# A change to a kernel

A Trainium2 kernel in raw Bass. Each change is traced through the code before it is run; then its result is given, and at the end why.

## The inputs

From the reference program:

~~~python
kernel_name = 'mk_gnn_resnorm_d4_gnn_r16_e42ae9'
~~~

The reference program's inputs, by name, type and shape:

~~~text
x: float32 [6250, 128]
src: int32 [100000]
dst: int32 [100000]
edge_attr_4: float32 [100000, 4]
edge_attr_8: float32 [100000, 8]
node_vec1: float32 [6250, 1]
L0_gnn_w_lin1_s: float32 [32, 32]
L0_gnn_w_lin1_v: float32 [32, 32]
L0_gnn_fc_w1: float32 [8, 64]
L0_gnn_fc_w2: float32 [64, 128]
L0_gnn_w_lin2_s: float32 [64, 32]
L0_gnn_w_lin2_v: float32 [64, 32]
L1_gnn_W0: float32 [128, 256]
L1_gnn_b0: float32 [256]
L1_gnn_W1: float32 [256, 256]
L1_gnn_b1: float32 [256]
L1_gnn_W2: float32 [256, 256]
L1_gnn_b2: float32 [256]
L1_gnn_W3: float32 [256, 128]
L1_gnn_b3: float32 [128]
L1_gnn_a0: float32 [1]
L1_gnn_a1: float32 [1]
L1_gnn_a2: float32 [1]
L1_gnn_g0: float32 [256]
L1_gnn_beta0: float32 [256]
L1_gnn_g1: float32 [256]
L1_gnn_beta1: float32 [256]
L1_gnn_g2: float32 [256]
L1_gnn_beta2: float32 [256]
L2_gnn_W_self: float32 [128, 128]
L2_gnn_b_self: float32 [128]
L2_gnn_W_neigh: float32 [128, 128]
L2_gnn_b_neigh: float32 [128]
L3_gnn_W_src: float32 [128, 128]
L3_gnn_W_dst: float32 [128, 128]
L3_gnn_att_src: float32 [2, 64]
L3_gnn_att_dst: float32 [2, 64]
L3_gnn_bias: float32 [128]
L3_gnn_prelu_w: float32 [128]
~~~

## The kernel

This version passes the check below. Parts that the changes do not touch are left out, as marked.

~~~python
import numpy as np
import concourse.bass as bass
from concourse import mybir
from contextlib import ExitStack
F32 = mybir.dt.float32
I32 = mybir.dt.int32
F16 = mybir.dt.float16
U32 = mybir.dt.uint32
ALU = mybir.AluOpType
ACT = mybir.ActivationFunctionType
AX = mybir.AxisListType
P = 128
# ... lines 13 to 23 left out
G8 = 8
NG = 104
RING = 4
NCH = NG * G8
assert NCH >= (TC * P + NB * (P - 1)) // P
SCG = TC // G8
# ... lines 30 to 44 left out
        self.sem, self.n = sem, 0
class Steps:
    def __init__(self, eng, count):
        self.eng, self.c, self.turn, self.per, self.k = eng, count, None, 0, 0
    def loop(self, turn, per):
        self.turn, self.per, self.k = turn, per, 0
# ... lines 51 to 54 left out
    def __call__(self, ins):
        ins.then_inc(self.c.sem, 1)
        if self.turn is None:
# ... lines 58 to 61 left out
    def reached(self):
        return self.c.n if self.turn is None else self.turn * self.per + (self.c.n + self.k)
    def wait(self, but=0):
        self.eng.wait_ge(self.c.sem, self.reached() - but)
class Chip:
    def __init__(self, nc, ctx):
        self.nc, self.ctx = nc, ctx
        sb = self.sb
        self.ps = ctx.enter_context(nc.psum_tensor("ps", [P, 8, 512], F32))
# ... lines 71 to 86 left out
        self.hot = sb("hot", [P, 2, G8, P])
        self.pay = sb("pay", [P, 2, G8, PW])
        self.iota_c = self.hot[0:64, 0, :, :].rearrange("p j n -> p (j n)")[:, 0:NCH]
        sem = self.sem
# ... lines 91 to 101 left out
        self.mm = sem("chunk_multiplied")
        self.added = sem("chunk_added")
# ... lines 104 to 160 left out
def sort_dve(c, s, dve, k, banks):
# ... lines 162 to 166 left out
    value, ones, total = in_banks(banks[2]), c.ps[:, banks[1], 0:1], in_banks(banks[1])
# ... lines 168 to 208 left out
    st(dve.tensor_scalar(s.ci[:, :], c.ps[:, banks[0], 0:NB], float(P - 1), None, ALU.add)).wait()
# ... lines 210 to 215 left out
    st(dve.tensor_tensor(base[:, :], s.exc[:, :], c.ps[:, banks[1], 0:NB], ALU.add)).wait()
# ... lines 217 to 219 left out
    st(dve.tensor_copy(s.end_t[0:NB, :], c.ps[0:NB, banks[2], 0:1])).wait()
# ... lines 221 to 223 left out
    for i, bank in enumerate((banks[3], banks[0])):
        st(dve.tensor_copy(c.bin_of[k][0:1, i * (NCH // 2):(i + 1) * (NCH // 2)], c.ps[0:1, bank, 0:NCH // 2]))
# ... lines 226 to 256 left out
def sort_pe(c, s, pe, banks):
    pe.wait_ge(s.counted.sem, s.counted.n + 1)
    pe.matmul(c.ps[:, banks[0], 0:NB], c.ones[:, :], s.cnt[:, :], start=True, stop=True)
    pe.matmul(c.ps[:, banks[1], 0:NB], c.upper[:, :], s.cnt[:, :], start=True, stop=True).then_inc(s.summed.sem, 1)
    pe.wait_ge(s.ended.sem, s.ended.n + 1)
    pe.transpose(c.ps[0:NB, banks[2], 0:P], s.inc[:, :], c.ident[:, :]).then_inc(s.turned.sem, 1)
    pe.wait_ge(s.passed.sem, s.passed.n + 1)
    half = NCH // 2
    for i, bank in enumerate((banks[3], banks[0])):
        last = pe.matmul(c.ps[0:1, bank, 0:half], c.ones[0:NT, 0:1], s.past[0:NT, i * half:(i + 1) * half],
# ... lines 267 to 271 left out
def fields(c, s, dve, index, place, of_index, of_place):
# ... lines 273 to 275 left out
    st(dve.tensor_copy(of_place, s.lof[place])).wait()
# ... lines 277 to 365 left out
def groups(eng, total, body, ahead=0, per=2):
# ... lines 367 to 369 left out
    with eng.Fori(1, turns - (ahead > 0)) as i:
        for h in range(per):
            body(i, h)
    if ahead:
# ... lines 374 to 379 left out
def after(i, h, by=1, per=2):
    if h + by < per:
        return i, h + by
    return None if isinstance(i, int) and i == NG // per - 1 else (i + 1, h + by - per)
def first(i):
    return isinstance(i, int) and i == 0
# ... lines 386 to 389 left out
def scatter_dst(c, A, s):
    nc = c.nc
    m = s.m
    n0 = SCG // 2
    def all_groups(eng, body):
        groups(eng, SCG, lambda i, h: body(i, h, G8))
        body(n0, 0, G8)
        body(n0, 1, REST)
    with nc.Block() as block:
        @block.sync
        def _(sp):
            def load(i, h, n):
                q = 2 * i + h
                width = G8 * P if n == G8 else E - SCG * G8 * P
                if not first(i):
# ... lines 405 to 408 left out
        def _(pe):
            def mlp(i, h, n):
                q = 2 * i + h
                pe.wait_ge(m.ea[h].sem, i * 16 + (m.ea[h].n + 16))
                for b in range(2):
                    w = min(512, n * P - 512 * b)
                    if not (first(i) and h == 0):
# ... lines 416 to 418 left out
                for b in range(2):
                    pe.wait_ge(m.silu.sem, q * 2 + (m.silu.n + b + 1))
                    if not (first(i) and h == 0):
# ... lines 422 to 428 left out
            with pe.Fori(SCG // 4, n0) as i:
                mlp(i, 0, G8)
                mlp(i, 1, G8)
            mlp(n0, 0, G8)
            mlp(n0, 1, REST)
# ... lines 434 to 440 left out
            st(dve.tensor_scalar(s.vsrc, s.vsrc, 1.0, None, ALU.add))
        @block.scalar
        def _(act):
            def payload(i, h, n):
                q = 2 * i + h
                for b in range(2):
                    w = min(512, n * P - 512 * b)
                    act.wait_ge(m.h_mm.sem, q * 2 + (m.h_mm.n + b + 1))
                    if not (first(i) and h == 0):
                        act.wait_ge(m.w_mm.sem, q * 2 + (m.w_mm.n + b - 1))
                    nc.scalar.activation(s.hid[:, b, 0:w], c.ps[0:64, b, 0:w], ACT.Silu).then_inc(m.silu.sem, 1)
                if not first(i):
                    act.wait_ge(m.sc[h].sem, i * (16 * G8) + m.sc[h].n)
                nc.scalar.activation(c.pay[:, h, 0:n, EV:EV + 5], s.fld[:, at(q, G8, 0, n), 1:6], ACT.Copy)
                for b in range(2):
                    k = min(4, n - 4 * b)
                    act.wait_ge(m.w_mm.sem, q * 2 + (m.w_mm.n + b + 1))
                    w4 = c.ps[:, 2 + b, :].rearrange("p (j a t u) -> p j a t u", j=4, a=2, t=2)
                    to = c.pay[:, h, 4 * b:4 * b + k, 0:P].rearrange("p j (a t u) -> p j a t u", a=2, t=2)
                    nc.scalar.activation(to[:, :, :, 1, :], w4[:, 0:k, :, 1, :], ACT.Copy)
                    for j in range(k):
                        last = nc.scalar.activation(to[:, j, :, 0, :], w4[:, j, :, 0, :], ACT.Copy,
                                                    scale=s.attr[:, at(q, G8, 4 * b + j, 1), 0])
                    last.then_inc(m.copied.sem, 1)
            act.wait_ge(s.prefilled.sem, s.prefilled.n)
            act.wait_ge(s.attr_loaded.sem, s.attr_loaded.n)
            all_groups(act, payload)
        @block.gpsimd
        def _(pool):
            pool.wait_ge(s.prefilled.sem, s.prefilled.n)
            for q in range(SCG + 1):
                c.hold(pool, m.copied, m.copied.n + 2 * q + 2)
                for j in range(G8 if q < SCG else REST):
                    t = q * G8 + j
                    pool.indirect_dma_start(s.dst_rows, bass.IndirectOffsetOnAxis(ap=s.pos_i[:, t:t + 1], axis=0),
                                            c.pay[:, q % 2, j, :], None).then_inc(m.sc[q % 2].sem, 16)
            pool.wait_ge(m.sc[0].sem, m.sc[0].n + 16 * G8 * (n0 + 1))
            pool.wait_ge(m.sc[1].sem, m.sc[1].n + 16 * (G8 * n0 + REST))
    for x in (m.h_mm, m.silu, m.w_mm, m.copied):
        x.n += 2 * (SCG + 1)
    m.ea[0].n += 16 * (n0 + 1)
    m.ea[1].n += 16 * (n0 + 1)
    end_sort(s)
    m.sc[0].n += 16 * G8 * (n0 + 1)
    m.sc[1].n += 16 * (G8 * n0 + REST)
def keep_src(c, s):
    nc = c.nc
    with nc.Block() as block:
        @block.vector
        def _(dve):
            st = Steps(dve, c.dve)
            st(dve.tensor_copy(s.kept_place, s.pos["src"]))
            st(dve.tensor_copy(s.kept_value, s.vsrc))
def split_src(c, s, dve):
    st = Steps(dve, c.dve)
    st(dve.memset(s.columns[:, :, TC:NCH], 0.0))
    for i, kept in enumerate((s.kept_place, s.kept_value)):
        st(dve.tensor_copy(s.col_i, kept)).wait()
        st(dve.tensor_scalar(s.col_h, s.col_i, 10, None, ALU.arith_shift_right)).wait()
        st(dve.tensor_scalar(s.col_i, s.col_i, 1023, None, ALU.bitwise_and)).wait()
        st(dve.tensor_copy(s.columns[:, 2 * i, 0:TC], s.col_h))
        st(dve.tensor_copy(s.columns[:, 2 * i + 1, 0:TC], s.col_i)).wait()
def join_src(c, s, dve):
    v, st = c.nc.vector, Steps(dve, c.dve)
    st(v.tensor_copy(s.sum_i, s.sums[:, 1, :])).wait()
    st(v.tensor_scalar(s.sum_h, s.sum_i, 8, None, ALU.arith_shift_right))
    st(v.tensor_scalar(s.sum_i, s.sum_i, 255, None, ALU.bitwise_and)).wait()
    st(v.tensor_copy(s.sums[:, 1, :], s.sum_h))
    st(v.tensor_scalar(c.lo["src"][:, :], s.sum_i, -1.0, None, ALU.add)).wait()
    st(v.scalar_tensor_tensor(c.idx["src"][:, :], s.sums[:, 0, :], 4.0, s.sums[:, 1, :], ALU.mult, ALU.add))
def load_bins(c, eng, k, q):
    _, vals = c.nc.values_load_multi_w_load_instructions(
        c.bin_of[k][0:1, at(q, G8, 0, G8)], engines=[eng], min_val=0, max_val=NB - 1,
        skip_runtime_bounds_check_because="the sort makes them from 0 to NB - 1")
    return vals
PLACES = 3
def lay_places(c, act, bank=PLACES):
    act.activation(c.ps[:, bank, 0:P], c.iota[:, :], ACT.Copy).then_inc(c.places_laid.sem, 1)
def wait_places(c, dve):
    dve.wait_ge(c.places_laid.sem, c.places_laid.n + 1)
def one_hot(c, h, places):
    c.nc.vector.tensor_tensor(c.hot[:, h, :, :], c.ps[:, PLACES, 0:P].unsqueeze(1).broadcast_to([P, G8, P]),
                              places.broadcast_to([P, G8, P]), ALU.is_equal).then_inc(c.hot_ready.sem, 1)
def add_chunk(c, dve, q, j, bin_, width, product):
    dve.wait_ge(c.mm.sem, q * G8 + (c.mm.n + j + 1))
    if not (first(q) and j == 0):
        dve.wait_ge(c.added.sem, q * G8 + (c.added.n + j))
    to = c.acc[:, bass.ds(bin_, 1), 0:width]
    c.nc.vector.tensor_tensor(to, to, product, ALU.add).then_inc(c.added.sem, 1)
def end_pass(c, per):
    c.mm.n += NCH
    c.added.n += NCH
    c.hot_ready.n += NG
    c.places_laid.n += 1
    for g in c.gathered[0:per]:
        g.n += 16 * NCH // per
def messages(c, s, table):
    nc = c.nc
    m = s.m
    rows3 = s.all_rows.rearrange("(p j) w -> p j w", p=P)
    rows_of = lambda r: ring_rows(c, r, D)
    ahead = 3
    bank = lambda q, j: (q * G8 + j) % ahead
    scaled_in = lambda b, t, j: c.ps[:, 4 + 2 * b:6 + 2 * b, (j % 4) * 3 * MUL:(j % 4 + 1) * 3 * MUL] if t is None else \
        c.ps[:, 4 + 2 * b + t, 0:4 * 3 * MUL].rearrange("p (j a u) -> p j a u", j=4, a=3)
    plain_in = lambda b: c.ps[:, 4 + 2 * b:6 + 2 * b, 4 * 3 * MUL:4 * 4 * MUL].rearrange("p t (j u) -> p t j u", j=4)
    with nc.Block() as block:
        @block.sync
        def _(sp):
            def load(i, r):
                q = RING * i + r
                if not first(i):
                    c.hold(sp, c.mm, q * G8 + (c.mm.n - (RING - 1) * G8))
                    sp.wait_ge(m.kept.sem, q + (m.kept.n - RING + 1))
                sp.dma_start(s.pay4[:, r, :, :], rows3[:, at(q, G8, 0, G8), :]).then_inc(m.pay[r].sem, 16)
            written_out(NG, load, RING)
        @block.scalar
        def _(act):
            def indices(i, r):
                q = RING * i + r
                act.wait_ge(m.pay[r].sem, i * 16 + (m.pay[r].n + 16))
                nc.scalar.activation(c.idx["dst"][:, at(q, G8, 0, G8)], s.pay4[:, r, :, SRC],
                                     ACT.Copy).then_inc(c.idx_ready.sem, 1)
                nc.scalar.activation(c.lo["dst"][:, at(q, G8, 0, G8)], s.pay4[:, r, :, LO],
                                     ACT.Copy).then_inc(m.kept.sem, 1)
            def scaled(i, r):
                q = RING * i + r
                if after(i, r, 2, RING):
                    indices(*after(i, r, 2, RING))
                act.wait_ge(m.pay[r].sem, i * 16 + (m.pay[r].n + 16))
                for j in range(G8):
                    if j % 4 == 0 and q:
                        act.wait_ge(m.prod.sem, m.prod.n + q * 2 + j // 4 - 1)
                    if j % 4 == 0:
                        w02 = s.pay4[:, r, j:j + 4, 0:P].rearrange("p j (t u) -> p t j u", t=4)[:, 0:4:2, :, :]
                        for t in range(2):
                            nc.scalar.activation(plain_in(j // 4)[:, t, :, :], w02[:, t, :, :], ACT.Copy)
                    w13 = s.pay4[:, r, j, 0:P].rearrange("p (t u) -> p t u", t=4)[:, 1:4:2, :]
                    for a in range(3):
                        to = scaled_in(j // 4, None, j)[:, :, a * MUL:(a + 1) * MUL]
                        last = nc.scalar.activation(to, w13, ACT.Copy,
                                                    scale=s.pay4[:, r, j, EV + a:EV + a + 1])
                    if j % 4 == 3:
                        last.then_inc(m.scaled.sem, 1)
            lay_places(c, nc.scalar)
            indices(0, 0)
            indices(0, 1)
            written_out(NG, scaled, RING)
        @block.gpsimd
        def _(pool):
            def ready(q):
                c.hold(pool, c.idx_ready, c.idx_ready.n + q + 1)
                if q >= RING:
                    c.hold(pool, m.prod, m.prod.n + 2 * (q - RING + 1))
            gather(c, pool, "dst", table, lambda q, j: rows_of(q % RING)[:, j, :], ready)
        @block.vector
        def _(dve):
            def hot(i, r):
                q = RING * i + r
                dve.wait_ge(m.pay[r].sem, i * 16 + (m.pay[r].n + 16))
                if not (first(i) and r < 2):
                    dve.wait_ge(c.mm.sem, q * G8 + (c.mm.n - G8))
                one_hot(c, r % 2, s.pay4[:, r, :, LO:LO + 1])
            def products(i, r, b, step):
                q = RING * i + r
                js = slice(4 * b, 4 * b + 4)
                w = plain_in(b)
                g = rows_of(r)[:, js, :].rearrange("p j (t u) -> p j t u", t=4)
                if step == 0:
                    if b == 0:
                        dve.wait_ge(c.gathered[r].sem, i * (16 * G8) + (c.gathered[r].n + 16 * G8))
                    if not (first(i) and r == 0):
                        dve.wait_ge(c.mm.sem, q * G8 + (c.mm.n + 4 * b + 4 - G8))
                    dve.wait_ge(m.scaled.sem, q * 2 + (m.scaled.n + b + 1))
                    if not (first(q) and b == 0):
                        dve.wait_ge(m.prod.sem, q * 2 + (m.prod.n + b))
                    nc.vector.tensor_tensor(s.dot, scaled_in(b, 1, 0), g[:, :, 1:4, :],
                                            ALU.mult).then_inc(m.dotted.sem, 1)
                elif step == 1:
                    nc.vector.tensor_tensor(s.prod4[:, js, 0, MUL:2 * MUL], w[:, 0, :, :], g[:, :, 0, :], ALU.mult)
                elif step == 2:
                    nc.vector.tensor_tensor(s.prod4[:, js, 1:4, 0:MUL], scaled_in(b, 0, 0),
                                            g[:, :, 0:1, :].broadcast_to([P, 4, 3, MUL]), ALU.mult)
                elif step == 3:
                    nc.vector.tensor_tensor(s.prod4[:, js, 1:4, MUL:2 * MUL],
                                            w[:, 1, :, :].unsqueeze(2).broadcast_to([P, 4, 3, MUL]), g[:, :, 1:4, :], ALU.mult)
                else:
                    dve.wait_ge(m.dotted.sem, q * 2 + (m.dotted.n + b + 1))
                    nc.vector.tensor_reduce(s.prod4[:, js, 0, 0:MUL], s.dot.rearrange("p j a u -> p j u a"),
                                            AX.X, ALU.add).then_inc(m.prod.sem, 1)
            def reduce(i, r):
                q = RING * i + r
                bins = load_bins(c, mybir.EngineType.DVE, "dst", q)
                products(i, r, 1, 0)
                for j in range(4):
                    add_chunk(c, dve, q, j, bins[j], AU, c.ps[:, bank(q, j):bank(q, j) + 1, 0:AU])
                    products(i, r, 1, j + 1)
                if after(i, r, 1, RING):
                    hot(*after(i, r, 1, RING))
                    products(*after(i, r, 1, RING), 0, 0)
                for j in range(4, G8):
                    add_chunk(c, dve, q, j, bins[j], AU, c.ps[:, bank(q, j):bank(q, j) + 1, 0:AU])
                    if after(i, r, 1, RING):
                        products(*after(i, r, 1, RING), 0, j - 3)
            wait_places(c, dve)
            hot(0, 0)
            for step in range(5):
                products(0, 0, 0, step)
            written_out(NG, reduce, RING)
        @block.tensor
        def _(pe):
            def product(i, r):
                q = RING * i + r
                pe.wait_ge(c.hot_ready.sem, q + (c.hot_ready.n + 1))
                for j in range(G8):
                    if j % 4 == 0:
                        pe.wait_ge(m.prod.sem, q * 2 + (m.prod.n + j // 4 + 1))
                    if q or j >= ahead:
                        pe.wait_ge(c.added.sem, q * G8 + (c.added.n + j - ahead + 1))
                    pe.matmul(c.ps[:, bank(q, j), 0:AU], c.hot[:, r % 2, j, :],
                              s.prod[:, j, 0:AU], start=True, stop=True).then_inc(c.mm.sem, 1)
            written_out(NG, product, RING)
    end_pass(c, RING)
    c.idx_ready.n += NG
    for p in m.pay:
        p.n += 16 * (NG // RING)
    m.kept.n += NG
    for x in (m.prod, m.scaled, m.dotted):
        x.n += 2 * NG
def ring_rows(c, r, width):
    return c.rows[:, r % 2, :, (r // 2) * width:(r // 2 + 1) * width]
def gather(c, pool, k, table, to, ready, size=G8, per=RING):
    for q in range(NCH // size):
        ready(q)
        for j in range(size):
            t = q * size + j
            pool.indirect_dma_start(to(q, j), None, table,
                                    bass.IndirectOffsetOnAxis(ap=c.idx[k][:, t:t + 1], axis=0)
                                    ).then_inc(c.gathered[q % per].sem, 16)
LAG = 2
OWN = 132
def row_of(c, s, r, j, used):
    if used <= GW // 2:
        return c.rows[:, r % 2, j, (r // 2) * (GW // 2):(r // 2) * (GW // 2) + used]
    if r < 2:
        return c.rows[:, r, j, 0:used]
    more = c.pay[:, :, :, :].rearrange("p h j w -> p (h j w)") if r == 2 else \
        s.hot_v[:, :, :, :].rearrange("p j a n -> p (j a n)")
    return more[:, j * HID:j * HID + used]
def aggregate(c, s, k, table, width, used, columns=(0, 0), before=None, bins=None):
    nc = c.nc
    n0, per = columns
# ... lines 693 to 700 stand in the diff
        def _(act):
            def value(q, r, j):
                t, z = q * per + j, (r * per + j) % 4
                act.wait_ge(m.column.sem, t + (m.column.n + 1))
                if not (isinstance(q, int) and t < 4):
                    act.wait_ge(m.placed.sem, t + (m.placed.n - 3))
                for i in range(2):
                    last = nc.scalar.activation(s.row_val[:, z, i, :], s.row_hot[:, z, :], ACT.Copy,
                                                scale=s.columns[:, 2 + i, at(q, per, n0 + j, 1)])
                last.then_inc(m.valued.sem, 1)
            def body(i, r):
                for j in range(per):
                    value(RING * i + r, r, j)
            lay_places(c, nc.scalar)
            if bins is not None:
                for k in range(NT):
                    act.wait_ge(m.turned.sem, m.turned.n + k + 1)
                    if k >= 4:
                        act.wait_ge(m.multiplied.sem, m.multiplied.n + k - 3)
                    nc.scalar.activation(s.ut4[:, k % 4, 0:P], c.ps[:, 4 + k % 2, 0:P], ACT.Copy).then_inc(m.back.sem, 1)
            if per:
                written_out(NG, body, RING)
            if per and last_:
                act.wait_ge(m.placed.sem, m.placed.n + NG * per)
                for i in range(2):
                    for b in range(2):
                        last = nc.scalar.activation(s.sums[:, i, b * half:(b + 1) * half],
                                                    c.ps[:, 4 + 2 * i + b, 0:half], ACT.Copy)
                last.then_inc(m.evicted.sem, 1)
        @block.gpsimd
        def _(pool):
            def ready(q):
                if q >= 2 * RING:
                    c.hold(pool, c.mm, c.mm.n + (q - 2 * RING + 1) * half_group)
            to = lambda q, j: row_of(c, s, q // 2 % RING, (q % 2) * half_group + j, used)[:, 0:width]
            gather(c, pool, k, table, to, ready, half_group, 2 * RING)
        @block.vector
        def _(dve):
            if before:
                before(dve)
            def column(q, r, j):
                t, z = q * per + j, (r * per + j) % 4
                if not (isinstance(q, int) and t < 4):
                    dve.wait_ge(m.placed.sem, t + (m.placed.n - 3))
                nc.vector.tensor_scalar(s.col_hot[:, z, :], s.wide, s.columns[:, 1, at(q, per, n0 + j, 1)], None,
                                        ALU.is_equal)
                nc.vector.tensor_scalar(s.row_hot[:, z, :], s.narrow, s.columns[:, 0, at(q, per, n0 + j, 1)], None,
                                        ALU.is_equal).then_inc(m.column.sem, 1)
            def hot(i, r):
                q = RING * i + r
                if not (first(i) and r < 2):
                    dve.wait_ge(c.mm.sem, q * G8 + (c.mm.n - G8))
                one_hot(c, r % 2, c.lo[k][:, at(q, G8, 0, G8)].unsqueeze(2))
            def own(k):
                dve.wait_ge(m.multiplied.sem, m.multiplied.n + k + 1)
                nc.vector.tensor_tensor(c.acc[:, k, OWN:OWN + D], c.ps[:, 6 + k % 2, 0:D], s.bself[:, :],
                                        ALU.add).then_inc(m.taken.sem, 1)
            def penalties():
                st = Steps(dve, c.dve)
                dve.wait_ge(m.sent.sem, m.sent.n + 32)
                st(nc.vector.tensor_copy(s.bin_all[:, :], s.bin_i[:, :]))
                st(nc.vector.memset(s.new_bin[:, :], 1.0)).wait()
                st(nc.vector.tensor_tensor(s.new_bin[:, 1:NCH], s.bin_all[:, 1:NCH], s.bin_all[:, 0:NCH - 1],
                                           ALU.not_equal)).wait()
                st(nc.vector.tensor_scalar(s.new_bin[:, :], s.new_bin[:, :], NEG, None, ALU.mult))
            def reduce(i, r):
                q = RING * i + r
                numbers = load_bins(c, mybir.EngineType.DVE, k, q)
# ... lines 769 to 775 stand in the diff
                    own(q // 2 - 1)
                if bins is not None and q == 9:
                    penalties()
            wait_places(c, dve)
            hot(0, 0)
            written_out(NG, reduce, RING)
        @block.tensor
        def _(pe):
            def place(t, r, opens=False, ends=False):
                pe.wait_ge(m.valued.sem, t + (m.valued.n + 1))
                for i in range(2):
                    for b in range(2):
                        last = pe.matmul(c.ps[:, 4 + 2 * i + b, 0:half], s.row_val[:, r, i, :],
                                         s.col_hot[:, r, b * half:(b + 1) * half], start=opens, stop=ends)
                last.then_inc(m.placed.sem, 1)
            def turn(k):
                if k >= 2:
                    pe.wait_ge(m.back.sem, m.back.n + k - 1)
                pe.transpose(c.ps[:, 4 + k % 2, 0:P], c.x[:, k, :], c.ident[:, :]).then_inc(m.turned.sem, 1)
            def multiply(k):
                pe.wait_ge(m.back.sem, m.back.n + k + 1)
                if k >= 2:
                    pe.wait_ge(m.taken.sem, m.taken.n + k - 1)
                pe.matmul(c.ps[:, 6 + k % 2, 0:D], s.ut4[:, k % 4, 0:P], s.wself[:, :], start=True,
                          stop=True).then_inc(m.multiplied.sem, 1)
            def product(i, r):
                q = RING * i + r
                if bins is not None and q < 2 * NT:
                    turn(q // 2) if q % 2 == 0 else multiply(q // 2)
                pe.wait_ge(c.hot_ready.sem, q + (c.hot_ready.n + 1))
                for j in range(G8):
# ... lines 807 to 823 stand in the diff
                sp.dma_start(bins, c.bin_of["dst"][:, :]).then_inc(m.sent.sem, 16)
                sp.wait_ge(m.sent.sem, m.sent.n + 16)
                sp.dma_start(s.bin_i[:, :], bins[0, :].partition_broadcast(P)).then_inc(m.sent.sem, 16)
                sp.wait_ge(m.sent.sem, m.sent.n + 32)
    end_pass(c, 2 * RING)
    if bins is not None:
        for x in (m.turned, m.back, m.multiplied, m.taken):
            x.n += NT
        m.sent.n += 32
    if per:
        for x in (m.column, m.valued, m.placed):
            x.n += NG * per
        m.evicted.n += last_
def node_product(c, s, feed, parts, part_width, products, steps, take):
    nc = c.nc
    m = s.m
    def tiles_of(eng, body):
        body(0)
        with eng.Fori(1, NB // 2 - 1) as i:
            body(i)
        body(NB // 2 - 1)
    last_ = lambda i: isinstance(i, int) and i == NB // 2 - 1
    with nc.Block() as block:
        @block.scalar
        def _(act):
            def fill(k, slot, free):
                if free:
                    act.wait_ge(m.turned.sem, k + (m.turned.n - 1))
                feed(k, slot).then_inc(m.fed.sem, 1)
            def body(i):
                if first(i):
                    fill(0, 0, False)
                    fill(1, 1, False)
                for slot in range(2):
                    k = 2 * i + slot
                    act.wait_ge(m.turned.sem, k + (m.turned.n + 1))
                    if not first(i):
                        act.wait_ge(m.multiplied.sem, k + (m.multiplied.n - 1))
                    nc.scalar.activation(s.ut[0:part_width, slot, 0:parts * P], c.ps[0:part_width, slot, 0:parts * P],
                                         ACT.Copy).then_inc(m.back.sem, 1)
                    if not last_(i):
                        fill(k + 2, slot, True)
            tiles_of(act, body)
        @block.tensor
        def _(pe):
            def turn(k, slot, free):
                if free:
                    pe.wait_ge(m.back.sem, k + (m.back.n - 1))
                c.hold(pe, m.fed, k + (m.fed.n + 1))
                for a in range(parts):
                    last = pe.transpose(c.ps[0:part_width, slot, a * P:(a + 1) * P],
                                        s.u[:, slot, a * part_width:(a + 1) * part_width], c.ident[:, :])
                last.then_inc(m.turned.sem, 1)
            def body(i):
                if first(i):
                    turn(0, 0, False)
                for slot in range(2):
                    k = 2 * i + slot
                    if not (last_(i) and slot == 1):
                        turn(k + 1, 1 - slot, not (first(i) and slot == 0))
                    pe.wait_ge(m.back.sem, k + (m.back.n + 1))
                    if not first(i):
                        pe.wait_ge(m.taken.sem, k + (m.taken.n - 1))
                    for a, w, lo, hi, start, stop in products:
                        last = pe.matmul(c.ps[:, 2 + slot, lo:hi], s.ut[0:part_width, slot, a * P:(a + 1) * P], w,
                                         start=start, stop=stop)
                    last.then_inc(m.multiplied.sem, 1)
            tiles_of(pe, body)
        @block.vector
        def _(dve):
            st = Steps(dve, c.dve)
            def body(i):
                st.loop(i, 2 * steps)
                for slot in range(2):
                    k = 2 * i + slot
                    dve.wait_ge(m.multiplied.sem, k + (m.multiplied.n + 1))
                    take(st, k, 2 + slot).then_inc(m.taken.sem, 1)
                assert st.k == st.per, (st.k, st.per)
            tiles_of(dve, body)
            st.end(NB // 2)
# ... lines 904 to 927 left out
def root(c, s, to, src, bias, width=None):
# ... lines 929 to 946 left out
def normalise(c, s, self_term=False, clear=False, table=None, out=None):
    nc = c.nc
    root(c, s, c.rstd[:, :], c.mv[:, :, 1], c.eps[:, 0:1], D)
    with nc.Block() as block:
# ... lines 951 to 964 left out
        def _(sp):
            for g in range(NSEG):
                sp.wait_ge(s.m.part.sem, s.m.part.n + g + 1)
                src = seg(c.acc, g)[:, :, 0:D] if self_term else seg(c.x, g)
                if out is None:
# ... lines 970 to 977 left out
            sp.wait_ge(c.store.sem, c.store.n + 16 * (NSEG + (out is not None)))
    s.m.part.n += NSEG
    c.store.n += 16 * (NSEG + (out is not None))
# ... lines 981 to 1008 left out
def turn_tiles(c, s, pe, of, parts, weights, width, slots, apart=False):
# ... lines 1010 to 1035 left out
def cut_moments(c, s, st, g, width, sign=1.0):
# ... lines 1037 to 1169 left out
def message_glue(c, s, table):
# ... lines 1171 to 1173 left out
    with nc.Block() as block:
# ... lines 1175 to 1195 left out
        def _(dve):
# ... lines 1197 to 1209 left out
            for k in range(NT):
# ... lines 1211 to 1214 left out
                bank = 2 + k % 2
                dve.wait_ge(m.multiplied.sem, m.multiplied.n + k + 1)
                v.tensor_tensor(node(k)[:, 0:MUL], node(k)[:, 0:MUL], c.ps[:, bank, 0:MUL], ALU.add)
                vec = node(k)[:, MUL:D].rearrange("p (u i) -> p i u", i=3)
                v.tensor_tensor(vec, vec, c.ps[:, bank, MUL:D].rearrange("p (i u) -> p i u", i=3),
# ... lines 1220 to 1340 left out
    width = D + HEADS
# ... lines 1342 to 1565 left out
def attend(c, s, table):
# ... lines 1567 to 1569 left out
    width = HEADS * HW
    half = NCH // 2
    places = 7
    bank = lambda j: (5, 6, 4)[j % 3]
    listed_in = lambda a, b: (6, 4, 0, 1)[2 * a + b]
    weight8 = c.ps[:, 4, 64:64 + HEADS * G8].rearrange("p (j a) -> p j a", j=G8)
    nxt = lambda i, r, by=1: after(i, r, by, RING)
    hot_of = lambda r: c.hot[:, r, :, :] if r < 2 else s.hot_more[:, r - 2, :, :]
    heads = lambda ap: ap.rearrange("p j (h u) -> p j h u", h=HEADS)
    with nc.Block() as block:
        @block.scalar
        def _(act):
            def masked(i, r, b):
# ... lines 1583 to 1589 left out
                if not first(q):
# ... lines 1591 to 1630 left out
            written_out(NG, body, RING)
# ... lines 1632 to 1638 left out
        def _(dve):
            st = Steps(dve, c.dve)
            def hot(i, r):
                q = RING * i + r
                if not first(i):
                    dve.wait_ge(c.mm.sem, q * G8 + (c.mm.n - (RING - 1) * G8))
# ... lines 1645 to 1657 left out
            def running_max(i, r, step):
# ... lines 1659 to 1662 left out
                if step == 0:
# ... lines 1664 to 1667 left out
                elif step == 1:
# ... lines 1669 to 1671 left out
                elif step == 2:
                    st(nc.vector.tensor_tensor(ou[:, 0], ou[:, 0], ad, ALU.add))
                elif step == 3:
                    st(nc.vector.scalar_tensor_tensor(ou, ou, SLOPE, ou, ALU.mult, ALU.max))
                else:
                    st(nc.vector.tensor_copy(s.nt8[:, :, 2:4], ou[:, 1]))
                    if not first(q):
# ... lines 1679 to 1697 left out
            def add(q, r, j, bin_):
                if j == 0:
                    dve.wait_ge(m.factored.sem, q + (m.factored.n + 1))
                dve.wait_ge(c.mm.sem, q * G8 + (c.mm.n + j + 1))
                for a in range(HEADS):
                    if not (first(q) and j == 0):
                        dve.wait_ge(c.added.sem, q * 2 * G8 + (c.added.n + 2 * j + a - 1))
                    to = c.acc[:, bass.ds(bin_, 1), a * HW:(a + 1) * HW].rearrange("p n u -> p (n u)")
                    nc.vector.scalar_tensor_tensor(to, to, s.factor[:, r % 2, j, a:a + 1],
                                                   c.ps[:, bank(j), a * HW:(a + 1) * HW],
                                                   ALU.mult, ALU.add).then_inc(c.added.sem, 1)
            def body(i, r):
# ... lines 1710 to 1712 left out
                if nxt(i, r, 2):
                    hot(*nxt(i, r, 2))
# ... lines 1715 to 1720 left out
                bins = load_bins(c, mybir.EngineType.DVE, "dst", q)
                for j in range(G8):
                    if nxt(i, r) and j < 5:
                        running_max(*nxt(i, r), j)
                    add(q, r, j, bins[j])
            wait_places(c, dve)
            hot(0, 0)
# ... lines 1728 to 1733 left out
            for step in range(5):
                running_max(0, 0, step)
            hot(0, 1)
            written_out(NG, body, RING)
            assert st.k == 11 * RING - 8
            st.c.n += (NG // RING) * 11 * RING - 8
        @block.tensor
        def _(pe):
            def turn(i, r, j):
                q = RING * i + r
                if j == 0:
                    pe.wait_ge(c.hot_ready.sem, q + (c.hot_ready.n + 1))
                    if not first(q):
# ... lines 1747 to 1751 left out
            def flip(i, r):
                q = RING * i + r
                for b in range(4):
                    pe.wait_ge(m.scaled.sem, q * 4 + (m.scaled.n + b + 1))
                    if not (first(q) and b < 2):
# ... lines 1757 to 1770 left out
            def product(i, r):
# ... lines 1772 to 1776 left out
                for j in range(G8):
                    before = j - 3 if j >= 3 else (-2, -1, -3)[j]
                    if q or before >= 0:
                        pe.wait_ge(c.added.sem, q * 2 * G8 + (c.added.n + 2 * before + 2))
                    pe.matmul(c.ps[:, bank(j), 0:width], hot_of(r)[:, j, :], s.wt[:, j, :],
                              start=True, stop=True).then_inc(c.mm.sem, 1)
                    if nxt(i, r, 2):
                        turn(*nxt(i, r, 2), j)
                if nxt(i, r):
                    pe.wait_ge(c.added.sem, q * 2 * G8 + (c.added.n + 2 * 5 + 2))
# ... lines 1787 to 1802 left out
            written_out(NG, product, RING)
# ... lines 1804 to 1806 left out
    c.added.n += NCH
    for x in (m.turned, m.back):
        x.n += 2 * NG
    for x in (m.scaled, m.flipped, m.reduced):
        x.n += 4 * NG
    for x in (m.looked, m.scored, m.powered, m.kept, m.weighted, m.masked, m.maxed, m.factored):
        x.n += NG
# ... lines 1814 to 1849 left out
def gnn(nc, A, out, upto=None):
    with ExitStack() as ctx:
# ... lines 1852 to 1856 left out
        def lay(width, dt=F32):
            a = flat[:, at_[0]:at_[0] + width]
            at_[0] += width
            return a if dt is F32 else a.bitcast(dt)
# ... lines 1861 to 1883 left out
        s.past = c.hot[0:64, 1, :, :].rearrange("p j n -> p (j n)")[:, 0:NCH]
# ... lines 1885 to 2039 left out
        s.bins = nc.dram_tensor("bins_of_chunks", (1, NCH), I32, kind="Internal").ap()
        run(c, A, s, out, (t0, t1, t2, t3, t4, t5, t6), upto)
def run(c, A, s, out, tables, upto):
    nc = c.nc
    t0, t1, t2, t3, t4, t5, t6 = tables
    ps, acc, x = c.ps, c.acc, c.x
# ... lines 2046 to 2071 left out
    aggregate(c, s, "dst", t2, HID, HID, (NG * 4, 2))
    conv_glue(c, s, 1, 2, t3, 2)
    aggregate(c, s, "dst", t3, HID, HID, (NG * 6, 2))
# ... lines 2075 to 2085 left out
    aggregate(c, s, "src", t5, D, D + 1, bins=s.bins)
# ... lines 2087 to 2119 left out
~~~

## The check

Each version is built for the chip and then run in the instruction-level simulator with its race detector on. The run must end, and the outputs must be finite and agree with the reference within bounds. A version can fail by a data race, a semaphore race, a deadlock, NaN or inf, wrong values, a read of memory that it has not written, or a refusal by the build. The simulator fills memory that was never written with NaN and refuses most reads of bytes that still belong to an earlier tile.

## Change 1, to the kernel above

~~~diff
--- before.py
+++ after.py
@@ -693,8 +693,12 @@
     half, half_group = NCH // 2, G8 // 2
     m = s.m
     step = G8 // per if per else 0
-    ahead = 3
-    bank = lambda q, j: (q * G8 + j) % ahead
+    side = 512 // used
+    ahead = 3 * side
+    def product_of(q, j):
+        t = (q * G8 + j) % ahead
+        return c.ps[:, t % 3:t % 3 + 1, t // 3 * used:(t // 3 + 1) * used]
+    lag = 3 if per == 4 else LAG
     last_ = n0 + per * NG == NCH
     with nc.Block() as block:
         @block.scalar
@@ -769,7 +773,7 @@
                 for j in range(G8):
                     if per and j % step == 0:
                         column(q, r, j // step)
-                    add_chunk(c, dve, q, j, numbers[j], used, c.ps[:, bank(q, j):bank(q, j) + 1, 0:used])
+                    add_chunk(c, dve, q, j, numbers[j], used, product_of(q, j))
                     if j == half_group - 1 and after(i, r, 1, RING):
                         hot(*after(i, r, 1, RING))
                 if bins is not None and q % 2 == 0 and 2 <= q < 2 * NT + 2:
@@ -807,17 +811,17 @@
                     if j % half_group == 0:
                         landed = c.gathered[2 * r + j // half_group]
                         pe.wait_ge(landed.sem, i * (16 * half_group) + (landed.n + 16 * half_group))
-                    if not (first(q) and j < ahead):
+                    if q * G8 + j >= ahead:
                         pe.wait_ge(c.added.sem, q * G8 + (c.added.n + j - ahead + 1))
-                    pe.matmul(c.ps[:, bank(q, j), 0:used], c.hot[:, r % 2, j, :], row_of(c, s, r, j, used),
+                    pe.matmul(product_of(q, j)[:, 0, :], c.hot[:, r % 2, j, :], row_of(c, s, r, j, used),
                               start=True, stop=True).then_inc(c.mm.sem, 1)
-                    if per and j % step == step - 1 and not (first(q) and j // step < LAG):
-                        place(q * per + (j // step - LAG), (r * per + j // step - LAG) % 4,
-                              opens=first(q) and j // step == LAG and n0 == 0)
+                    t = q * per + j // step - lag if per else -1
+                    if t >= 0 and j % step == step - 1:
+                        place(t, t % 4, opens=t == 0 and n0 == 0)
             written_out(NG, product, RING)
             if per:
-                for z in range(LAG):
-                    place(NG * per - LAG + z, (RING * per + z - LAG) % 4, ends=last_ and z == LAG - 1)
+                for t in range(NG * per - lag, NG * per):
+                    place(t, t % 4, ends=last_ and t == NG * per - 1)
         @block.sync
         def _(sp):
             if bins is not None:
~~~

### Trace

**Step 1. Hunks in order.**
- Hunk 1 (`aggregate` head): `ahead = 3` becomes `3 * side` with `side = 512 // used`. `bank` becomes `product_of`, a [P, 1, used] slice of PSUM banks 0 to 2 at column `t // 3 * used`. A `lag` of 3 or `LAG` = 2 is added.
- Hunk 2 (vector `reduce`): `add_chunk` reads `product_of(q, j)`; semaphores `c.mm` and `c.added`.
- Hunk 3 (tensor `product`): the `c.added` guard, the matmul output slice, the `place` index and `opens`, and the tail loop; semaphores `c.added`, `c.mm`, `m.valued`, `m.placed`.

**Step 2. Is `q` a Python integer where the new code needs one?** `q * G8 + j >= ahead` and `t >= 0` need plain numbers. The old body already tests `q < 2 * NT` on the tensor queue and `q == 9` on the vector queue, under the same `written_out(NG, ..., RING)`. The body of `written_out` is left out, but those tests only work on unrolled integers. The new arithmetic therefore stays static.

**Step 3. Slot shapes.** One printed call is `aggregate(c, s, "src", t5, D, D + 1, bins=s.bins)`. `messages` splits a D-wide row as `(t u)` with t=4, and splits `0:P` likewise with `MUL` columns in each part, so MUL = 32 and D = 128.
- That gives `used` = 129, `side` = 3, `ahead` = 9.
- The slots are columns 0:129, 129:258 and 258:387 of banks 0, 1 and 2. All lie inside 512, and each start is 4-byte aligned in fp32.
- The matmul output is `product_of(q, j)[:, 0, :]`, [128, 129] within one bank, which is legal. The vector operand is [P, 1, 129], matching `to`.
- `HID` is defined in left-out lines, so its `side` cannot be stated.

Bank 3 (places) and banks 4 to 7 are not reached, since `t % 3` is at most 2.

**Step 4. Does a `start=True` matmul in one slot harm a neighbour slot of the bank?** The Trainium skill, on PSUM, says `first_mm` clears written bits over the whole bank but leaves the data. Each product is a single start-and-stop matmul with nothing accumulating later, so cleared bits cost nothing. Values survive.

**Step 5. Is a slot overwritten before it is added?** Chunk n writes slot n % 9. Guard: `pe.wait_ge(c.added.sem, q * G8 + (c.added.n + j - ahead + 1))`.
- n = 9 (q=1, j=1): waits added ≥ base + 1, so chunk 0 is consumed. Same slot.
- n = 400 (q=50, j=0): waits for base + 392, so chunk 391 is consumed; 400 % 9 = 4 and 391 % 9 = 4.
- n = 831: waits for base + 823, so chunk 822.
- n = 0 to 8: no wait, and nine distinct slots.

On the reader's side, `dve.wait_ge(c.mm.sem, q * G8 + (c.mm.n + j + 1))` orders the read after its own matmul. Byte by byte, the ring is sound.

**Step 6. Is the ring sound bank by bank?** This is a separate question, because three slots now share one bank.
- Chunk 0: bank 0, columns 0:129. Chunk 3: t = 3, bank 3 % 3 = 0, columns 129:258. Chunk 6: bank 0, columns 258:387.
- The tensor queue at q=0, j=3 tests `3 >= 9`, which is false, so there is no wait on `c.added`. Its gathered half covers j = 0 to 3 and its one-hot is the one already waited for at j=0. So chunk 3's matmul follows chunk 2's at once.
- On the vector queue, `add_chunk` for chunk 0 starts when mm reaches base + 1 and reads bank 0 on all 128 partitions.

Nothing orders chunk 0's vector read against chunk 3's tensor write. In the middle trip, the guard of n = 400 (t = 4, bank 1) waits only for chunk 391. Chunks 394 (t = 7) and 397 (t = 1) are in bank 1 too, and 397 may be in the middle of its read. At the end, n = 831 (t = 3, bank 0) waits only for chunk 822, while 825 and 828 share bank 0.

Before the change, n waited for n − 3, so the two chunks that might still be read lay in the other two banks. The old distance of 3 was exactly the bank distance; the new guard drops that edge.

The Trainium skill, on PSUM, states that two engines on one bank and quadrant at once raise `PSUM_COLLISION`, at disjoint columns too, that the hardware does not arbitrate, and that guarding must be by bank × quadrant, not by address. All four quadrants are touched on both sides here. Does another wait close it? `hot_ready` for group q+1 is incremented in the middle of group q on the vector queue, after add j=3 is issued. That holds the tensor engine only at group boundaries, not within a group. `gathered` depends on `c.mm`, not on `c.added`. Neither supplies the missing edge.

**Step 7. `place` with the new lag.** For per = 2: step 4, lag 2. At q=0, t is −2 then −1, so nothing is placed; at q=1, j=3, t = 0. The old index 1·2 + 0 − 2 = 0 agrees. The slot `t % 4` equals the old `(r * per + ...) % 4`, since RING · per is a multiple of 4. For per = 4 the step is 2 and lag 3: t = 0 arrives at q=0, j=7, and `opens` is true there if n0 is 0. The tail covers the last `lag` indices, so all NG · per places are issued once.

With per = 0, the conditional makes t = −1 before `j // step` or `j % step` is evaluated, so no division by zero.

**Step 8. Could lag 3 deadlock the four-slot ring?** `column(u)` waits `placed` ≥ u − 3, that is place(u−4). At lag 3 that place is issued after chunk 2(u−1) + 1 = 2u − 1. The vector queue before column(u) has issued adds through chunk 2u − 1, so it already awaited that matmul. place(u−4) also needs value(u−4), which needs column(u−4), issued earlier. The cycle stays open. For u = 415, place(411) follows chunk 829, and the vector queue has added through 829.

**Step 9. Own-term path with `bins`.** multiply(k) at q = 2k+1 needs own(k−2), done at the end of q = 2k−2 on the vector queue. Those matmuls have already been issued. A deeper `ahead` does not tighten this, and banks 4 to 7 are alternated as before.

**Step 10. Weighing.** Indices, shapes, counts and the lag hold. What remains is step 6: tensor writes into banks 0 to 2 unordered with vector reads of the same bank, certain in form for the 129-wide call and for any call with `side` above 1. The values would be right if only bytes counted, so the doubt is whether bank sharing at disjoint columns is reported. The check's race detector is expected to report it as a PSUM bank conflict.

Verdict before the run: it fails with a data race (chance of passing: 24 in 100).

### Result

The version failed with a data race.

~~~text
PsumBankConflict: PSUM bank conflict (core 0): DVE READ(ps) and the earlier PE WRITE(ps) both use PSUM bank 0, partitions 0-31, and nothing orders them: the earlier instruction is PE instruction #2120 and engine DVE is only synchronized with PE instructions through #2117.
Prior Instruction I-41692 :  PE Matmult out=[dt.float32@ps_set+128:[[4096, 128], [1, 128]]] in=[dt.float32@rows_set+780:[[4160, 128], [1, 128]], dt.float32@hot_set+384:[[2048, 128], [1, 128]]] start_tensor_calc=True stop_tensor_calc=True tile_size=(128, 128) tile_position=(0, 0)  update:S[chunk_multiplied]++1
Current Instruction I-31001 : DVE TensorTensor out=[dt.float32@acc_set:R[DVE_tmp_31006][[13000, 128], [1, 128]]] in=[dt.float32@acc_set:R[DVE_tmp_31006][[13000, 128], [1, 128]], dt.float32@ps_set:[[4096, 128], [1, 128]]] op=AluOpType.add  update:S[chunk_added]++1
~~~

## Trying a fix

Step 6 found this: PE #2120, writing `ps_set+128` from `rows_set+780` (3 × 260) and `hot_set+384` (3 × 128), is chunk 3; DVE reads chunk 0 in bank 0, synchronized only through #2117. Bank-contiguous slots, ordered both ways per bank, keep the deeper ring.

~~~diff
--- before.py
+++ after.py
@@ -698,5 +698,5 @@
     def product_of(q, j):
         t = (q * G8 + j) % ahead
-        return c.ps[:, t % 3:t % 3 + 1, t // 3 * used:(t // 3 + 1) * used]
+        return c.ps[:, t // side:t // side + 1, t % side * used:(t % side + 1) * used]
     lag = 3 if per == 4 else LAG
     last_ = n0 + per * NG == NCH
@@ -774,4 +774,6 @@
                     if per and j % step == 0:
                         column(q, r, j // step)
+                    if (q * G8 + j) % side == 0:
+                        dve.wait_ge(c.mm.sem, c.mm.n + min(q * G8 + j + side, NCH))
                     add_chunk(c, dve, q, j, numbers[j], used, product_of(q, j))
                     if j == half_group - 1 and after(i, r, 1, RING):
@@ -812,6 +814,6 @@
                         landed = c.gathered[2 * r + j // half_group]
                         pe.wait_ge(landed.sem, i * (16 * half_group) + (landed.n + 16 * half_group))
-                    if q * G8 + j >= ahead:
-                        pe.wait_ge(c.added.sem, q * G8 + (c.added.n + j - ahead + 1))
+                    if q * G8 + j >= ahead and (q * G8 + j) % side == 0:
+                        pe.wait_ge(c.added.sem, q * G8 + (c.added.n + j - ahead + side))
                     pe.matmul(product_of(q, j)[:, 0, :], c.hot[:, r % 2, j, :], row_of(c, s, r, j, used),
                               start=True, stop=True).then_inc(c.mm.sem, 1)
~~~

DVE starts a bank only after its last matmul; PE refills it only after its last add. The new risk is deadlock: DVE waits at most three chunks ahead at width 128, yet `hot` for the next group is issued four chunks before that group, and the places needed lag further behind. `min` covers the partial last bank at `side` 3. The remaining doubt is a second fault in left-out calls, so passing is likely. Chance of passing: 84 in 100.

The patched version passed the check.

The run confirms that ordering both queues per bank removes the conflict and that the run ends without deadlock; the version was not run on a chip. The patch cures the fault, and the ring keeps its 3 × `side` slots and the lag. It gives up overlap within a bank: its first add waits for its last matmul, and a refill waits for its last add. No hunk was tested alone. `messages`, with one chunk per bank, needs no mending.

## Why change 1 failed

The deciding rule is the Trainium skill's page on PSUM: two engines on one bank and quadrant at once raise `PSUM_COLLISION`, disjoint columns included, without arbitration, and reads can return wrong data. Before the change, `ahead = 3` with one chunk per bank made the slot guard a bank guard as well. A chip would be harmed whenever the two overlap (not run).

The trace in hindsight. Step 6 decided it, and its missing edge is the one reported. The trace worked with the 129-wide call (`side` 3, `ahead` 9); the failing one is 128 wide (`side` 4, `ahead` 12), and the printed lines do not show which call that is. Chunk 3 falls in bank 0 either way. Step 2 rested on the left-out `written_out`, step 3 on inferred values of MUL and D. The result settles step 10's doubt: the detector does report bank sharing at disjoint columns. Steps 7 to 9, on the lag and the own-term path, had no part in this failure; the patched version keeps those lines and passes.

To carry over. When a PSUM ring is deepened by packing several slots into one bank, check that each write by one engine and each read by another in the same bank and 32-partition quadrant are ordered one way or the other, whichever slots they touch.
